# A change to a kernel

A Trainium2 kernel in Tile. Each change is traced through the code before it is run; then its result is given, and at the end why.

## The inputs

From the reference program:

~~~python
kernel_name = 'mk_seq_preln_d4_jaxref_r8_2dfd1f'
~~~

The reference program's inputs, by name, type and shape:

~~~text
L0_attn_x: float32 [4, 1024, 128]
L0_attn_Wq: float32 [128, 128]
L0_attn_Wk: float32 [128, 128]
L0_attn_Wv: float32 [128, 128]
L0_attn_Wb: float32 [128, 8]
L0_attn_ln_w: float32 [128]
L0_attn_ln_b: float32 [128]
L0_ffn_W1: float32 [128, 512]
L0_ffn_b1: float32 [512]
L0_ffn_quantum_phases: float32 [512]
L0_ffn_quantum_weights_real: float32 [512]
L0_ffn_quantum_weights_imag: float32 [512]
L0_ffn_W2: float32 [512, 128]
L0_ffn_b2: float32 [128]
L1_attn_W_Q: float32 [128, 128]
L1_attn_W_KV: float32 [128, 256]
L1_attn_W1: float32 [128, 128]
L1_attn_b1: float32 [128]
L1_attn_W2: float32 [128, 128]
L1_attn_b2: float32 [128]
L1_ffn_gate_w: float32 [128, 8]
L1_ffn_gate_b: float32 [8]
L1_ffn_expert_w: float32 [8, 128, 128]
L1_ffn_expert_b: float32 [8, 128]
L2_attn_Wq: float32 [128, 128]
L2_attn_bq: float32 [128]
L2_attn_Wk: float32 [128, 128]
L2_attn_bk: float32 [128]
L2_attn_Wv: float32 [128, 1024]
L2_attn_bv: float32 [1024]
L2_attn_gamma: float32 [128]
L2_attn_beta: float32 [128]
L2_ffn_W_r: float32 [128, 128]
L2_ffn_W_k: float32 [128, 128]
L2_ffn_W_v: float32 [128, 128]
L2_ffn_mu_r: float32 [128]
L2_ffn_mu_k: float32 [128]
L3_attn_q_w: float32 [128, 128]
L3_attn_k_w: float32 [128, 128]
L3_attn_v_w: float32 [128, 128]
L3_attn_out_w: float32 [128, 128]
L3_attn_out_b: float32 [128]
L3_ffn_w_gate: float32 [8, 128]
L3_ffn_w1: float32 [8, 128, 64]
L3_ffn_w2: float32 [8, 64, 128]
L3_ffn_w3: float32 [8, 128, 64]
L3_ffn_sw1: float32 [128, 128]
L3_ffn_sw2: float32 [128, 128]
L3_ffn_sw3: float32 [128, 128]
L3_ffn_expert_bias: float32 [8]
~~~

## The kernel

This version passes the check below. Parts that the changes do not touch are left out, as marked.

~~~python
import math
from contextlib import ExitStack
import concourse.bass as bass
import concourse.tile as tile
from concourse import mybir
from concourse._compat import with_exitstack
from concourse.masks import make_identity
F32 = mybir.dt.float32
AF = mybir.ActivationFunctionType
ALU = mybir.AluOpType
AX = mybir.AxisListType
PSUM = bass.MemoryType.PSUM
P = 128
NB, SEQ, D = 4, 1024, 128
TPB = SEQ // P
# ... lines 16 to 20 left out
class Net:
# ... lines 22 to 72 left out
    def layernorm(self, twice=None):
        tc = self.tc
        with tc.tile_pool(name="ln", bufs=2) as pool, tc.tile_pool(name="ln_ps", bufs=4, space=PSUM) as ps:
# ... lines 76 to 81 left out
    def ln_moments(self, pool, b, twice=None):
# ... lines 83 to 87 left out
        if twice is None:
# ... lines 89 to 141 left out
    def ln_scale(self, pool, ps, b, by, twice=None):
# ... lines 143 to 145 left out
        for n in range(TPB // 4):
# ... lines 147 to 151 left out
            if twice is not None:
# ... lines 153 to 170 left out
    def l0_attn(self):
        nc, tc = self.nc, self.tc
        wkvb, wq, ln_w, ln_b = self.l0
        H, HD, C = 8, 16, 32
        NS, LAG = SEQ // C, 15
# ... lines 176 to 178 left out
        with ExitStack() as c_:
            one = c_.enter_context(tc.tile_pool(name="dn1", bufs=1))
            two = c_.enter_context(tc.tile_pool(name="dn2", bufs=2))
            dram = c_.enter_context(tc.tile_pool(name="dnd", bufs=1, space=bass.MemoryType.DRAM))
            ld = dram.tile([NS, NB, H, C, C], F32, tag="ld", name="ld")
            td = dram.tile([NS, NB, H, C, C], F32, tag="td", name="td")
# ... lines 185 to 197 left out
            vk = one.tile([P, NS, H, 2 * HD], F32, tag="vk", name="vk")
            beta = one.tile([P, NS, H], F32, tag="beta", name="beta")
            rn = one.tile([P, NS, H], F32, tag="rn", name="rn")
# ... lines 201 to 209 left out
            above = one.tile([P, C, C], F32, tag="above", name="above")
# ... lines 211 to 245 left out
            psm = c_.enter_context(tc.tile_pool(name="dnm", bufs=2, space=PSUM))
            sp = psp.tile([P, 2, NB, 64], F32, tag="sp", name="sp")
            z = ups[0].rearrange("p a b -> p (a b)")
            def no_state():
                for g in range(2):
                    mm(
                        sp[:, g].rearrange("p a b -> p (a b)"), lhsT=z[:, 0:P], rhs=z, start=g == 0, stop=True,
                        skip_group_check=True,
                    )
# ... lines 255 to 267 left out
            def normalize(i):
                xns[i] = xn = two.tile([P, NB, D], F32, tag="xn", name="xn")
                for b in range(NB):
                    rows = self.x[:, b * TPB + i, :]
                    sl, bl = srs[:, b, i : i + 1], snm[:, b, i : i + 1]
                    if i < 2:
                        nc.scalar.activation(xn[:, b, :], rows, AF.Identity, bias=bl, scale=sl)
                    else:
                        nc.gpsimd.tensor_scalar(xn[:, b, :], rows, sl, bl, ALU.mult, ALU.add)
            def turn(i):
                xn = xns.pop(i)
                for b in range(NB):
                    nc.tensor.transpose(xp[:, b, :], xn[:, b, :], self.ident)
                nc.scalar.copy(
                    tok[:, 4 * i : 4 * i + 4].rearrange("p c (b t) -> p b c t", b=NB),
                    xp.rearrange("p b (c t) -> p b c t", c=4),
                )
# ... lines 285 to 289 left out
            def rest(i):
                vbs[i] = [psm.tile([P, 2, 136], F32, tag="sm", name="vp") for _ in range(2)]
                for j in range(4):
                    mm(vbs[i][j // 2][:, j % 2, :], lhsT=tok[:, 4 * i + j], rhs=wkvb[:, P:], start=True, stop=True)
            def project(i):
                keys(i)
                rest(i)
            def take_keys(i):
                c4 = slice(4 * i, 4 * i + 4)
                nc.scalar.copy(vk[:, c4, :, 0:HD], half(i).rearrange("p c (h d) -> p c h d", h=H))
                sqs[i] = sq = two.tile([P, 4, H, HD], F32, tag="on", name="sq", bufs=3)
                nc.gpsimd.tensor_mul(sq, vk[:, c4, :, 0:HD], vk[:, c4, :, 0:HD])
            def gate(i):
                sgs[i] = sg = two.tile([P, 1024], F32, tag="mt", name="sg")[:, 0 : 4 * 136].rearrange("p (c d) -> p c d", c=4)
                for k, vp in enumerate(vbs[i]):
                    nc.scalar.activation(sg[:, 2 * k : 2 * k + 2, :], vp, AF.Sigmoid)
            def strengths(i):
                nc.vector.tensor_copy(beta[:, 4 * i : 4 * i + 4, :], sgs[i][:, :, P:])
            def gated(i):
                vs[i] = v = two.tile([P, 4, D], F32, tag="on", name="v", bufs=3)
                for k, vp in enumerate(vbs.pop(i)):
                    own = slice(2 * k, 2 * k + 2)
                    nc.vector.tensor_mul(v[:, own, :], vp[:, :, 0:P], sgs[i][:, own, 0:P])
                    yield
                del sgs[i]
            def values(i):
                c4 = slice(4 * i, 4 * i + 4)
                nc.gpsimd.tensor_mul(
                    vk[:, c4, :, HD:], vs.pop(i).rearrange("p c (h d) -> p c h d", h=H),
                    beta[:, c4, :].unsqueeze(3).to_broadcast([P, 4, H, HD]),
                )
            def squares(i):
                nc.vector.tensor_reduce(rn[:, 4 * i : 4 * i + 4, :], sqs.pop(i), axis=AX.X, op=ALU.add)
            def roots(lo, hi):
                nc.scalar.activation(rn[:, lo:hi, :], rn[:, lo:hi, :], AF.Sqrt)
            def inverses(lo, hi):
                own = rn[:, lo:hi, :]
                nc.vector.tensor_scalar_max(own, own, 1e-12)
                nc.vector.reciprocal(own, own)
# ... lines 329 to 335 left out
            def flip(c):
# ... lines 337 to 345 left out
                yield
# ... lines 347 to 351 left out
            def gram(c):
                kt, bt = kT[c]
                sc = score(kt, bt, 0)
                yield
# ... lines 356 to 363 left out
            def solve(n, part):
# ... lines 365 to 368 left out
                for j in range(PARTS[part], PARTS[part + 1]):
                    yield
# ... lines 371 to 376 left out
                    yield
# ... lines 378 to 382 left out
            def by_turns(runs):
                while runs:
                    runs = [r for r in runs if next(r, self) is not self]
                    yield
# ... lines 387 to 402 left out
                wp = psm.tile([P, 2, P], F32, tag="sm", name="wp")
# ... lines 404 to 419 left out
                    upper.unsqueeze(1).unsqueeze(2).to_broadcast([P, 4, 2, P]),
                )
                del kT[c]
                return mt
            outs = {}
            def of(n):
                return self.x.rearrange("p (b t) d -> p t b d", b=NB)[:, n]
            def reload(n):
                o = two.tile([P, NB, D], F32, tag="on", name="on", bufs=3)
                nc.sync.dma_start(o, od[:, n * P : (n + 1) * P, :].rearrange("b p d -> p b d"))
                outs[n] = [o]
            def moments(n):
                o = outs[n][0]
                mv = two.tile([P, NB, 2], F32, tag="mv", name="mv", bufs=3)
                for b in range(NB):
                    st = two.tile([P, 6], F32, tag="st", name="st", bufs=4)
                    nc.vector.bn_stats(st, o[:, b, :])
                    nc.vector.bn_aggr(mv[:, b, :], st)
                outs[n].append(mv)
            def root(n):
                rs = two.tile([P, NB], F32, tag="rs", name="rs")
                nc.scalar.activation(rs, outs[n][1][:, :, 1], AF.Sqrt, bias=self.eps)
                outs[n].append(rs)
            def norm(n):
                o, mv, rs = outs.pop(n)
                nc.vector.reciprocal(rs, rs)
                for b in range(NB):
                    nc.vector.scalar_tensor_tensor(o[:, b, :], o[:, b, :], mv[:, b, 0:1], ln_w, ALU.subtract, ALU.mult)
                    xs = of(n)[:, b, :]
                    nc.vector.scalar_tensor_tensor(xs, o[:, b, :], rs[:, b : b + 1], xs, ALU.mult, ALU.add)
            def next_moments(n):
                for b in range(NB):
                    nc.vector.bn_stats(self.st0[:, b, n, :], of(n)[:, b, :])
            wus = {}
            def every(k):
                n = (slot - k) // 4
                return (n,) if (slot - k) % 4 == 0 and 0 <= n < NS // 4 else ()
            parts = {}
            for n in range(NS // 4):
                for i in range(8):
                    when = 4 * n - 10 + i
                    if n == 0:
                        when = -10 + i // 2
                    elif n == 1:
                        when = -6 + i
                    parts.setdefault(when, {}).setdefault(n, []).append(i)
            def several(n, own):
                for i in own:
                    yield from solve(n, i)
            def busy(n):
                for _ in range(n):
                    mm(wide[:, 0, 0:256], lhsT=z[:, 0:P], rhs=z, start=True, stop=True)
            def both(g):
                for _ in g:
                    pass
            busy(34)
            for b in range(NB):
                for i in range(TPB):
                    nc.vector.bn_stats(self.st0[:, b, i, :], self.x[:, b * TPB + i, :])
                    if (b, i) == (NB - 1, 1):
                        combine(0, 2)
                        normalize(0)
                        turn(0)
                        normalize(1)
                        project(0)
                        turn(1)
                        keys(1)
            take_keys(0)
            take_keys(1)
            combine(2, TPB)
            squares(0)
            squares(1)
            roots(0, 8)
            inverses(0, 8)
            gate(0)
            strengths(0)
            both(gated(0))
            first = [(flip(c), gram(c)) for c in range(4)]
            def go(c, k, end=False):
                if end:
# ... lines 500 to 578 stand in the diff
                ahead = []
# ... lines 580 to 588 stand in the diff
                    for g in range(2):
                        with_state(up, wus.pop(c) if g else wus[c], g)
                if 0 <= c + LAG + 1 < NS:
                    ahead.append(flip(c + LAG + 1))
                if 4 <= c + LAG < NS:
                    ahead.append(gram(c + LAG))
                for step in ahead[0:1]:
                    next(step)
                for step in ahead[1:]:
                    next(step)
                if run:
                    ux = two.tile([P, 2, NB, 64], F32, tag="ux", name="ux")
                    for b in range(NB):
                        nc.scalar.mul(ux[:, :, b, :], up, nbb[:, b : b + 1])
                for step in ahead[0:1]:
                    next(step, None)
                if run:
                    u = ups[c % 2]
# ... lines 607 to 617 stand in the diff
                    for g in range(2):
                        mm(
                            sp[:, g].rearrange("p a b -> p (a b)"),
                            lhsT=kns[c % len(kns)][:, 4 * g : 4 * g + 4, :].rearrange("p a b -> p (a b)"),
                            rhs=ux[:, g].rearrange("p a b -> p (a b)"), start=False, stop=True, skip_group_check=True,
                        )
                    if c + 1 < NS:
                        for j in range(4):
                            r, d = slice(32 * j, 32 * j + HD), slice(HD * j, HD * j + HD)
                            nc.scalar.copy(Ss[(c + 1) % 2][r, :, :, d], sp[r, :, :, d])
                new = apply(c + 1) if 0 <= c + 1 < NS else None
                if run:
                    oT = psm.tile([P, 2, P], F32, tag="sm", name="oT")
                    for g in range(2):
                        for j in range(4):
                            mm(
                                oT[32 * j : 32 * j + 32, g, :], lhsT=u[:, 4 * g + j, :], rhs=mt[:, 2 * j + g, :],
                                start=True, stop=True,
                            )
                    ot = two.tile([P, 2, P], F32, tag="ot", name="ot")
                    nc.scalar.copy(ot, oT)
                if new is not None:
                    wus[c + 1] = wu = two.tile([P, 2, P], F32, tag="wu", name="wu")
                    nc.scalar.copy(wu, new)
                if 0 <= c + 2 < NS:
                    late[c + 2] = attend(c + 2)
                for g in range(2):
                    for i in every(g - 4):
                        query(i, g)
                if run:
                    op = psm.tile([P, 2, 64], F32, tag="sm", name="op")
                    for g in range(2):
                        with_state(op, qs[c // 4][:, c % 4], g, g == 0)
                    for g in range(2):
                        mm(
                            op[:, g, :], lhsT=ot[:, g, :], rhs=pick.rearrange("p j v -> p (j v)"),
                            start=False, stop=True, skip_group_check=True,
                        )
                    o = two.tile([P, D], F32, tag="o", name="o")
                    nc.scalar.copy(o, op.rearrange("p g d -> p (g d)"))
                    nc.sync.dma_start(od[:, c * C : (c + 1) * C, :], o)
                if 0 <= slot < TPB:
                    nc.gpsimd.tensor_add(of(slot), of(slot), ln_b.unsqueeze(1).to_broadcast([P, NB, D]))
                if slot in reloads:
                    reload(reloads.index(slot))
                if slot - 1 in reloads:
                    moments(reloads.index(slot - 1))
                if slot - 2 in reloads:
                    norm(reloads.index(slot - 2))
                if slot - 3 in reloads:
                    next_moments(reloads.index(slot - 3))
    def l0_ffn_load(self):
        W2 = self.w["L0_ffn_W2"]
        self.f0 = dict(
            W1=self.mat("L0_ffn_W1"),
            W2=self.load("L0_ffn_W2", W2.rearrange("(c p) d -> p c d", p=P), [P, 4, D]),
            b1=self.mat("L0_ffn_b1"), th=self.mat("L0_ffn_quantum_phases"),
            wr=self.mat("L0_ffn_quantum_weights_real"), wi=self.mat("L0_ffn_quantum_weights_imag"),
            b2=self.spread("L0_ffn_b2"),
        )
    def turns(self, pool, r, shape):
        nc = self.nc
        n = pool.tile(shape, F32, tag="rnd", name="rnd")
        nc.vector.tensor_scalar(n, r, MAGIC, MAGIC, ALU.add, ALU.subtract)
        nc.vector.tensor_sub(r, r, n)
    def l0_ffn(self, behind):
        nc, tc, f = self.nc, self.tc, self.f0
        NF = 4
        INV = 1.0 / (2.0 * math.pi)
        TWO_PI = 6.283185
        with ExitStack() as c_:
            ln = c_.enter_context(tc.tile_pool(name="f0l", bufs=2))
            few = c_.enter_context(tc.tile_pool(name="f0m", bufs=4))
            lps = c_.enter_context(tc.tile_pool(name="f0q", bufs=2, space=PSUM))
            two = c_.enter_context(tc.tile_pool(name="f0", bufs=3))
            one = c_.enter_context(tc.tile_pool(name="f0c", bufs=1))
            ph = c_.enter_context(tc.tile_pool(name="f0h", bufs=3, space=PSUM))
            po = c_.enter_context(tc.tile_pool(name="f0o", bufs=2, space=PSUM))
            pk = c_.enter_context(tc.tile_pool(name="f0k", bufs=1, space=PSUM))
            ang = one.tile([P, 3, NF], F32, tag="ang", name="ang")
# ... lines 698 to 764 left out
    def l1_attn(self):
# ... lines 766 to 769 left out
        with ExitStack() as c_:
# ... lines 771 to 775 left out
            def project(bs, few, ln, lps, ps):
                by = self.ln_roots(few, bs)
                if bs[0] == 0:
                    self.l1_mask(ln, mask)
                for b, m in zip(bs, by):
                    self.ln_scale(ln, lps, b, m)
                    for s in range(0, SEQ, 512):
                        for dst, cols in ((kT, slice(0, 128)), (vT, slice(128, 256))):
                            pp = ps.tile([P, 512], F32, tag="pp" if ps.name == "f0k" else "hp", name="pp")
                            nc.tensor.matmul(
                                pp, lhsT=wkv[:, cols], rhs=self.tok(b * TPB + s // P, 512), start=True, stop=True
                            )
                            at = dst[:, s // CH : (s + 512) // CH, b, :]
                            px = pp.rearrange("p (c t) -> p c t", t=CH)
                            if dst is kT:
                                nc.vector.tensor_copy(at, px)
                            else:
                                nc.scalar.copy(at, px)
            self.l0_ffn(project)
# ... lines 795 to 798 left out
        with tc.tile_pool(name="l1o", bufs=2) as two, tc.tile_pool(name="l1q", bufs=2, space=PSUM) as ps:
# ... lines 800 to 836 left out
    def l1_rounds(self, keep, kT, vT, mask):
# ... lines 838 to 846 left out
        with ExitStack() as c_:
# ... lines 848 to 855 left out
            both = one.tile([P, 2], F32, tag="both", name="both")
            nc.vector.memset(both[:, 0:1], 1.0)
            nc.vector.memset(both[:, 1:2], 0.5)
# ... lines 859 to 873 left out
                    self.all = two.tile([P, ITERS + 2, 2, P], F32, tag="all", name="all", bufs=3)
# ... lines 875 to 974 left out
            for c in range(NC):
# ... lines 976 to 1027 left out
                mm(ub, lhsT=q.dh, rhs=both, start=True, stop=True)
# ... lines 1029 to 1124 left out
    def gates(self, pool, psum, w, bias, t0=0, n=NT):
# ... lines 1126 to 1130 left out
        if bias is None:
# ... lines 1132 to 1143 left out
    def l1_ffn(self):
# ... lines 1145 to 1147 left out
        with ExitStack() as c:
            ln = c.enter_context(tc.tile_pool(name="f1l", bufs=2))
            lps = c.enter_context(tc.tile_pool(name="f1q", bufs=2, space=PSUM))
# ... lines 1151 to 1156 left out
            ps = c.enter_context(tc.tile_pool(name="f1p", bufs=2, space=PSUM))
# ... lines 1158 to 1162 left out
                sm = one.tile([P, TPB], F32, tag="sm", name="sm")
# ... lines 1164 to 1216 left out
    def attentions(self):
# ... lines 1218 to 1221 left out
        LAG = 11
# ... lines 1223 to 1231 left out
        with ExitStack() as c:
# ... lines 1233 to 1241 left out
            vp = sm.tile([P, P], F32, tag="sm", name="vp")
# ... lines 1243 to 1254 left out
            cp = sm.tile([P, 1], F32, tag="sm", name="cp")
# ... lines 1256 to 1281 left out
            state = [dict(q=qring[m % 3], k=kring[m % 3]) for m in range(M)]
            batch = [dict() for _ in range(2 * NB)]
            for m, st in enumerate(state):
                L = st["L"] = two_ if m < three.first else three
                st["b"], st["g"] = divmod(m - L.first, L.G)
                st["n"] = st["b"] + (NB if L is three else 0)
# ... lines 1288 to 1290 left out
            def pair(name):
                return [pap.tile([P, 512], F32, tag="pa", name=name) for _ in range(2)]
# ... lines 1293 to 1304 left out
            def value(n):
# ... lines 1306 to 1312 left out
                if L is three:
# ... lines 1314 to 1323 left out
            def project(n, name):
                ba = batch[n]
                L, b = ba["L"], ba["b"]
                w_, col_ = (L.wk, L.kcol) if name == "k" else (L.wq, L.qcol)
                ba[name] = t = wide(name)
                pp = pair("pp")
                for i in range(2):
                    nc.tensor.matmul(pp[i], lhsT=w_, rhs=self.tok(b * TPB + 4 * i, 512), start=True, stop=True)
                lo, hi = halves(t)
                if col_ is None:
                    nc.scalar.copy(lo, pp[0])
                    nc.vector.tensor_copy(hi, pp[1])
                else:
                    nc.scalar.activation(lo, pp[0], AF.Identity, bias=col_)
                    if n < 2:
                        nc.scalar.activation(hi, pp[1], AF.Identity, bias=col_)
                    else:
                        nc.vector.tensor_scalar_add(hi, pp[1], col_)
# ... lines 1342 to 1363 left out
            def negate(m, h):
                st = state[m]
                bm, nm = st["bm"][h], nms[h]
                if st["L"] is two_:
# ... lines 1368 to 1395 left out
            def scan(m, turn, hp):
                st = state[m]
                i, n = turn // 2, turn % 2
# ... lines 1399 to 1410 left out
            def block_maxima(st, out, n, ps):
                if st["L"] is three and n == 1:
# ... lines 1413 to 1417 left out
            def scan_alone(m, turn):
                st = state[m]
                i, n = turn // 2, turn % 2
                bm = maxima(m)
                banks = [bank() for _ in range(4)] if n else pair("pa") + pair("pa")
# ... lines 1423 to 1430 left out
            def weigh(m, turn, js, banks):
                st = state[m]
                n, kc = turn // TPB, turn % TPB
                es = st.setdefault("es", {})
                if turn not in es:
                    es[turn] = two.tile([P, 4, 512], F32, tag="es", name="es", bufs=3)
                for j, pb in zip(js, banks):
# ... lines 1438 to 1442 left out
                def exps():
                    for j, pb in zip(js, banks):
                        nc.scalar.activation(es[turn][:, j, :], pb, AF.Exp, scale=st["L"].scale)
                return exps
            def bank(name="pb"):
                return sm.tile([P, 512], F32, tag="sm", name=name)
            def gather(m, turn, alone):
                st = state[m]
                g, H = st["g"], st["L"].H
                n, kc = turn // TPB, turn % TPB
                if turn == 0:
                    st["oT"] = two.tile([P, SEQ], F32, tag="oT", name="oT")
                es, po = st["es"].pop(turn), bank("po")
# ... lines 1456 to 1473 left out
            def at(turn, rnd, what, *args):
                jobs.setdefault((turn, rnd), []).append((what, args))
# ... lines 1476 to 1484 left out
            def heads(n):
# ... lines 1486 to 1497 left out
                def turn():
                    ov = o.rearrange("p (s r) -> p r s", r=8)
                    tp = turned("tp2", lambda r: ov[:, r, :])
                    ob = wide("w0").rearrange("p (h r d) -> p h r d", h=H, r=8)
                    for i in range(2):
                        own = slice(4 * i, 4 * i + 4)
                        nc.vector.tensor_mul(
                            ob.rearrange("p h r d -> p r h d")[:, own], tp[i].rearrange("p (r h d) -> p r h d", r=4, h=H),
                            rec[:, own].unsqueeze(3).to_broadcast([P, 4, H, HD]),
                        )
                    nc.gpsimd.tensor_add(xs, xs, ob.rearrange("p h r d -> p h (r d)"))
                return weights, turn
            def mixed_heads(n):
# ... lines 1511 to 1526 left out
                def turn():
                    tp = turned("tp2", lambda i: o[:, i * P : i * P + P])
                    for i, s in enumerate(four):
                        nc.vector.tensor_mul(
                            att[:, s].rearrange("p i (h d) -> p i h d", h=H), tp[i].rearrange("p (i h d) -> p i h d", i=4, h=H),
                            rec[:, s].unsqueeze(3).to_broadcast([P, 4, H, HD]),
                        )
# ... lines 1534 to 1541 left out
                return weights, turn, back, out
# ... lines 1543 to 1605 left out
            def receptance(key):
                rp = products("rp", lambda i: key["mr"][:, i * P : i * P + P], wr)
                key["r"] = wide("w3")
                for r, p in zip(halves(key["r"]), rp):
# ... lines 1610 to 1618 left out
            def squares(key, half):
                s = slice(512 * half, 512 * half + 512)
                nc.gpsimd.tensor_mul(key["ka"][:, s], key["ka"][:, s], key["ka"][:, s])
            def values(key):
                vp = products("vp", lambda i: key["ka"][:, i * P : i * P + P], wh)
                for r, p in zip(halves(key["r"]), vp):
                    nc.vector.scalar_tensor_tensor(r, r, 1.0, p, ALU.add, ALU.mult)
# ... lines 1626 to 1630 left out
            def finish(n):
                for i, step in enumerate((heads if n < NB else mixed_heads)(n)):
                    at(batch[n]["last"] + LAG + 21 + 2 * i, 1, step)
            for n in range(2 * NB):
                L, t = batch[n]["L"], batch[n]["first"] * TURNS
                batch[n]["last"] = u = t + (L.G - 1) * TURNS
                if 0 < n < 2 * NB - 1:
                    at(u + 4, 1, project, n + 1, "k")
                    at(u + 7, 1, project, n + 1, "q")
                if n != 1:
                    at(t + 4, 1, value, n)
                at(u + LAG + TURNS + 2, 1, finish, n)
                if n < NB:
# ... lines 1644 to 1655 left out
                    at(f + 26, 1, squares, key[1], 0)
                    at(f + 26, 1, squares, key[1], 1)
                    at(f + 28, 1, values, key[1])
# ... lines 1659 to 1682 left out
            for name in ("k", "q"):
                project(0, name)
                spread(0, name)
            for i, (what, args) in enumerate(((project, (1, "k")), (project, (1, "q")), (value, (1,)))):
# ... lines 1687 to 1692 left out
            def roots():
                by.extend(self.ln_roots(two, range(NB - 1)))
# ... lines 1695 to 1702 left out
            at(ends + 1, 1, roots)
# ... lines 1704 to 1734 left out
    def l2_attn_load(self):
        self.a2 = dict(
# ... lines 1737 to 1745 left out
    def l3_attn_load(self):
        self.a3 = dict(
# ... lines 1748 to 1750 left out
    def l3_ffn_load(self):
# ... lines 1752 to 1755 left out
        self.f3 = dict(
            gate=self.mat("L3_ffn_w_gateT"), w13=w13,
# ... lines 1758 to 1773 left out
    def l3_ffn(self):
# ... lines 1775 to 1777 left out
        with ExitStack() as c:
            one = c.enter_context(tc.tile_pool(name="f3c", bufs=1))
            two = c.enter_context(tc.tile_pool(name="f3", bufs=2))
            ps = c.enter_context(tc.tile_pool(name="f3p", bufs=2, space=PSUM))
# ... lines 1782 to 1798 left out
            score = self.gates(one, ps, f["gate"], None)
# ... lines 1800 to 1922 left out
def kernel(**inputs):
    import numpy as np
    import concourse.bacc as bacc
    from concourse.bass_utils import run_bass_kernel_spmd
    laid = dict(inputs)
# ... lines 1928 to 1948 left out
~~~

## The check

Each version is built for the chip and then run in the instruction-level simulator with its race detector on. The run must end, and the outputs must be finite and agree with the reference within bounds. A version can fail by a data race, a semaphore race, a deadlock, NaN or inf, wrong values, a read of memory that it has not written, or a refusal by the build. The simulator fills memory that was never written with NaN and refuses most reads of bytes that still belong to an earlier tile. Tile gives a tile its slot at its first write; tiles of one tag take their slots in the order in which the code first writes them, while other ready work may be reordered; a deadlock over slots is found when the kernel is built.

## Change 1, to the kernel above

~~~diff
--- before.py
+++ after.py
@@ -500,79 +500,84 @@
                     next(first[c][k], None)
                 else:
                     next(first[c][k])
+            def enter(i):
+                turn(i)
+                project(i)
+            def leave(i):
+                take_keys(i)
+                gate(i)
+                strengths(i)
+                both(gated(i))
+                squares(i)
             go(0, 0)
             go(0, 0, True)
             go(1, 0)
             go(0, 1)
+            rest(1)
             go(1, 0, True)
-            go(0, 1, True)
-            rest(1)
             gate(1)
             strengths(1)
             both(gated(1))
+            go(0, 1, True)
+            normalize(2)
             go(2, 0)
             go(1, 1)
+            normalize(3)
+            enter(2)
             go(2, 0, True)
             go(1, 1, True)
+            values(0)
+            leave(2)
             go(3, 0)
-            values(0)
             go(2, 1)
-            normalize(2)
+            normalize(4)
+            enter(3)
             go(3, 0, True)
             go(2, 1, True)
+            values(1)
+            leave(3)
+            normalize(5)
             go(3, 1)
-            values(1)
-            turn(2)
-            project(2)
+            enter(4)
             go(3, 1, True)
-            normalize(3)
-            projects = dict(zip((-11, -9, -7, -5, -3), range(3, TPB)))
-            takes = dict(zip((-12, -10, -8, -6, -4, -2), range(2, TPB)))
-            norms = {-9: (8, 16), -1: (16, NS)}
-            def finish(i):
-                if i is None:
-                    return
-                yield
-                strengths(i)
-                yield
-                yield from gated(i)
-                yield
-                squares(i)
+            values(2)
+            leave(4)
+            normalize(6)
+            enter(5)
+            values(3)
+            leave(5)
+            normalize(7)
+            enter(6)
+            values(4)
+            leave(6)
+            enter(7)
+            values(5)
+            leave(7)
+            values(6)
+            values(7)
+            roots(8, NS)
+            inverses(8, NS)
+            no_state()
             def cuts():
                 runs = [several(n, parts[slot][n]) for n in sorted(parts.get(slot, ()))]
-                for _ in by_turns(runs + [finish(takes.get(slot - 1))]):
+                for _ in by_turns(runs):
                     pass
             for slot in range(3 - LAG, -2):
                 c = slot
                 cuts()
-                if slot in norms:
-                    roots(*norms[slot])
-                    inverses(*norms[slot])
                 f, g = flip(c + LAG + 1), gram(c + LAG) if c + LAG > 3 else None
-                if slot in projects:
-                    turn(projects[slot])
                 if g:
                     next(g)
                 next(f)
                 if g:
                     next(g, None)
                 next(f, None)
-                if slot - 1 in takes:
-                    values(takes[slot - 1])
-                if slot in takes:
-                    take_keys(takes[slot])
-                    gate(takes[slot])
-                if slot in projects:
-                    project(projects[slot])
-                if slot + 1 in projects and slot > -12:
-                    normalize(projects[slot + 1])
-                if slot == -10:
+                if slot == -8:
                     masks()
                 for g in range(2):
                     for i in every(g - 4):
                         query(i, g)
             reloads = [NS - TPB - 1 + i for i in range(TPB - 1)] + [NS]
-            no_state()
             for slot in range(-2, NS + 4):
                 c = slot
                 run = 0 <= c < NS
@@ -580,9 +585,6 @@
                 if 0 <= c + 2 < NS:
                     fetch(c + 2)
                 cuts()
-                if slot in norms:
-                    roots(*norms[slot])
-                    inverses(*norms[slot])
                 if run:
                     mt = late.pop(c)
                     up = psm.tile([P, 2, 64], F32, tag="sm", name="up")
@@ -607,11 +609,6 @@
                     nc.scalar.mul(u[:, :, 0:HD], heads(up.rearrange("p g d -> p (g d)")), -1.0)
                 for step in ahead[1:]:
                     next(step, None)
-                if slot - 1 in takes:
-                    values(takes[slot - 1])
-                if slot in takes:
-                    take_keys(takes[slot])
-                    gate(takes[slot])
                 if slot - 2 in reloads:
                     root(reloads.index(slot - 2))
                 if run:
~~~

### Trace

1. The diff, hunk by hunk.
- Hunk 1, top: new helpers `enter(i)` (`turn`, `project`) and `leave(i)` (`take_keys`, `gate`, `strengths`, `gated`, `squares`). They touch `xp`, `tok`, `vk`, `beta`, `rn`, PSUM tag "sm" (bufs=2), SBUF tags "xn" (2), "mt" (2), "on" (3).
- Hunk 1, middle: `rest(1)` moves ahead of `go(1, 0, True)` and `go(0, 1, True)`. All blocks 2 to 7 are normalized, projected and taken before the slot loop. `values(0)` and `values(1)` move later. `roots(8, NS)` and `inverses(8, NS)` run once. `no_state()` moves ahead of the first loop.
- Hunk 1, end: `finish`, `projects`, `takes`, `norms` and their uses are removed. `masks()` moves from slot -10 to slot -8.
- Hunk 2: `roots`/`inverses` leave the second loop.
- Hunk 3: `values`, `take_keys`, `gate` leave the second loop.

2. Tag "on", the tiles. `take_keys` writes `sq` on GpSimd (`nc.gpsimd.tensor_mul(sq, ...)`) and `squares` reads it on VectorE. `gated` writes `v` on VectorE, half by half, and `values` reads it on GpSimd. Both tiles carry `tag="on"` with `bufs=3`. A slot is freed when every accessor of its tile, reader or writer, has run.

3. Tag "on", new order by hand, with the live set after each call.
- sq0, sq1 written, both read by `squares(0)`, `squares(1)`: {}.
- `gated(0)`: {v0}. `gated(1)`: {v0, v1}. `values(0)`: {v1}.
- `leave(2)`: sq2 gives {v1, sq2}; v2 gives {v1, sq2, v2}, three of three; `squares(2)` leaves {v1, v2}.
- `values(1)`: {v2}. `leave(3)`: {v2, sq3, v3}, then {v2, v3}.
- Middle trip: `values(3)`: {v4}; `leave(5)`: {v4, sq5, v5}, then {v4, v5}.
- Last: `values(5)`: {v6}; `leave(7)`: {v6, sq7, v7}; `values(6)`, `values(7)`: {}.
Does a first write ever need a slot whose reader stands behind it? Each `values(i-2)` is written before `leave(i)`, so the peak is 3 and every freeing read precedes the write that needs it. `values(i)` reads only v_i and `beta` rows 4i..4i+3, both made in `leave(i)`. No cycle forms on this tag.

4. Tag "xn", bufs=2. xn0 and xn1 are popped by `turn(0)`, `turn(1)` before the diff. Then `normalize(2)`, `normalize(3)`: two live. `enter(2)` frees xn2; `normalize(4)`: {3, 4}; `enter(3)`; `normalize(5)`: {4, 5}; `enter(4)`; `normalize(6)`: {5, 6}; `enter(5)`; `normalize(7)`: {6, 7}; `enter(6)`, `enter(7)`. The peak equals the two slots, and each `xns.pop(i)` follows its `normalize(i)`. `combine(2, TPB)` has already written `srs` and `snm` for i from 2 to 7.

5. Tag "sm" in PSUM, bufs=2, from `rest`. `rest(i)` makes two `vp` tiles of [P, 2, 136] fp32, 1088 bytes, one bank each, which fill both slots. They are freed by `gate(i)` (ScalarE) and `gated(i)` (VectorE). For block 0, `both(gated(0))` precedes the diff. `rest(1)` is now followed by `go(1, 0, True)` and only then `gate(1)`. Does a `go` step take an "sm" tile while both slots are held? In the old order `rest(1)` was followed at once by `gate(1)`, but `project(2)` was followed by `go(3, 1, True)`, `normalize(3)` and the whole start and end of `flip(4)` in slot -12 before `gate(2)`. With both slots held by vp2 there, an "sm" write in the end of `gram` or in either half of `flip` would have deadlocked the old build. So those three steps allocate no "sm" tile.

6. The same tag, new windows between `enter(i)` and `leave(i)`. For i=2: `go(2, 0, True)`, `go(1, 1, True)`, `values(0)`. For i=3: `go(3, 0, True)`, `go(2, 1, True)`, `values(1)`. For i=4: `go(3, 1, True)`, `values(2)`. For 5 to 7: only `values`. These are ends of `flip` and ends of `gram`, the kinds cleared in step 5. The start of `gram`, which calls `score`, always comes after a `leave`, with both slots already given back. The bodies of `flip`, `gram` and `score` are left out, so whether they share `xp` or `half(i)` with `turn` and `keys` is not printed.

7. That sharing, as far as the old order shows it. The new order calls `enter(2)` with `flip(2)` and `gram(1)` both started and not ended. The old order called `turn(2)`, `project(2)` with `gram(3)` open, so an open `gram` is not disturbed by them. For an open `flip` the old loop placed `turn` before `next(f)` and `project` after `next(f, None)`, which gives no evidence. `rest(1)` inside open `flip(1)` writes only fresh "sm" tiles. `enter(2)` and `enter(3)` inside an open `flip` remain the unprinted point: if `flip` stages its transpose in `xp` or in a `half`, the later write lands before the end of `flip` reads it.

8. `half(i)` for keys. `keys(i)` in `enter(i)` is always followed by `take_keys(i)` in `leave(i)` before `enter(i+1)`. One block's keys are pending at a time; `keys(0)` and `keys(1)` were taken before the diff.

9. Tag "mt", bufs=2. `gate(i)` writes `sg`; `strengths(i)` and `gated(i)` read it right after, for blocks 2 to 7 within the same `leave`. One tile is live at a time, and `del sgs[i]` runs because `both` exhausts the generator.

10. `rn`. `roots(0, 8)` covers chunks 0 to 7, used by `flip(0..3)` and the first loop trips. `roots(8, NS)` covers 8..31 after `squares(2)` to `squares(7)` have written 4i..4i+3, that is 8..31. The first loop runs slots -12 to -3 with `flip(4)` to `flip(13)`; all of `rn`, `beta` and `vk` are written by then. Each entry gets one root and one inverse, as with (8,16) and (16,32) before.

11. `self.x`. `normalize` reads it earlier than before; the `ln_b` add at slots 0..7 comes later still. The reads see the original rows.

12. `no_state()` earlier. It writes zeros into `sp` from `z`, with `start=g == 0` clearing the bank's bits and both matmuls setting them over 2×256 columns, 2048 bytes, a whole bank. `z` was already read by `busy(34)`. The Trainium skill, PSUM — Partial Sum Buffer, says a start flag clears bits only in the bank holding its output, so starts in other tiles' banks during slots -12 to -3 leave `sp` alone. The printed lines touch `sp` next at slot 0. If `ups[0]` holds zeros at the old position, nothing printed writes it before `u = ups[c % 2]` at slot 0.

13. `masks()` at slot -8. A printed user, of `upper`, sits in `attend`, first called at slot -2. `solve` starts at slot -10 (`when = -10 + i // 2`), and in the old order `cuts()` at slot -10 ran before `masks()`, so parts 0 and 1 do not need it. `gram(0..5)` also ran before it. `query` first runs when (slot-k) is 0 with k=-4 or -3... that is slots -4 and -3, after -8. The body of `masks` is left out; parts 2 to 7 run the same loop of `solve` as parts 0 and 1.

14. Weighing. Every tag count in the printed lines fits: "on" peaks at 3 of 3, closed by `values(i-2)` standing before `leave(i)`; "xn" at 2 of 2; "sm" is held only across steps that take no slot. The riskiest new access is `enter(2)` inside open `flip(2)`, which rests on unprinted buffers; the printed `rest` writes only its own tiles. No printed line leads to a fault, so the forecast is a pass, with wrong values or a slot deadlock as the remaining possibilities.

Verdict before the run: it passes the check (chance of passing: 66 in 100).

### Result

The version passed the check.

## Why change 1 passed

A near version deadlocked:

~~~text
DeadlockException: Deadlock detected!
Tile v_425 (needed by I-426, InstTensorTensor from kernel.py::312) is waiting for a slot of tag 'on' of pool 'dn2' (bufs=3); all of that tag's slots are held by sq_419, v_316, v_359.
Tile vp_458 (needed by I-460, InstMatmult from kernel.py::293) is waiting for a slot of tag 'sm' of pool 'dnm' (bufs=2); all of that tag's slots are held by vp_402, vp_403.
If the tiles on a line above must be live at the same time, raise bufs= for their tag or give some of them another tag.
  line 1937, in kernel: with tile.TileContext(nc) as tc:
~~~

From that version to this one:

~~~diff
--- before.py
+++ after.py
@@ -527,4 +527,5 @@
             go(2, 0, True)
             go(1, 1, True)
+            values(0)
             leave(2)
             go(3, 0)
@@ -534,19 +535,25 @@
             go(3, 0, True)
             go(2, 1, True)
+            values(1)
             leave(3)
-            values(0)
             normalize(5)
             go(3, 1)
             enter(4)
             go(3, 1, True)
+            values(2)
             leave(4)
             normalize(6)
             enter(5)
+            values(3)
             leave(5)
             normalize(7)
             enter(6)
+            values(4)
             leave(6)
             enter(7)
+            values(5)
             leave(7)
+            values(6)
+            values(7)
             roots(8, NS)
             inverses(8, NS)
@@ -566,6 +573,4 @@
                     next(g, None)
                 next(f, None)
-                if slot + 13 < TPB:
-                    values(slot + 13)
                 if slot == -8:
                     masks()
~~~

The tightest place is tag "on" with `bufs=3`, shared by `sq` and `v`. The deciding rule is a count from the code. Each `leave(i)` writes `sq`, then `v`, and frees `sq` only at `squares(i)`, so it needs two slots and tolerates one older `v`.

`values(0)` before `leave(2)` frees v0. The live set is then v1, sq2, v2, three of three. `values(i-2)` does the same before every later `leave(i)`.

In the near version `values(0)` stood after `leave(3)`. At `gated(2)`, v0, v1 and sq2 were live and v2 was a fourth tile. The message shows this: v_425 waits while sq_419, v_316 and v_359 hold the slots, likely v2 waiting on sq2, v0 and v1.

The second line follows from the first. vp_402 and vp_403, likely block 2's pair, are read by the stalled `tensor_mul` in `gated`, so vp_458, likely from `rest(3)`, gets no "sm" slot.

Tile brought neither `squares(2)` nor `values(0)` forward; the message does not say why. That deadlock was found at build, so no program existed. This version on a chip: not run.

The trace in hindsight. The forecast was right. Step 3 decided it: peak three of three on "on", closed by `values(i-2)` before `leave(i)`.

Three phrases that do not hold as written:
- Step 1, "`values(0)` and `values(1)` move later": they now precede `go(3, 0)` and `go(3, 1)`, which they used to follow; they are later only against the work of blocks 2 to 4 that was pulled forward, such as `turn(2)`.
- Step 6, "always comes after a `leave`": `go(0, 1)` and `go(1, 1)` precede the first `leave` and follow `both(gated(0))` and `both(gated(1))`.
- Step 3, "both made in `leave(i)`": blocks 0 and 1 have no `leave`; their `v` and `beta` rows come from the separate `strengths` and `gated` calls.

Steps 5 to 7 and 13 rested on left-out lines (`flip`, `gram`, `score`, `masks`, `solve`), inferred from the old order. The pass settles, in the simulator only, `enter(2)` and `enter(3)` inside an open `flip`, and `masks()` at slot -8.

To carry over. When pipelined steps are pulled into straight-line code and two kinds of tile share one pool tag, list the live tiles after each call against `bufs`. Check that the read which frees a slot is written before the first write that needs it, without counting on Tile to move that read forward.
